# A change to a kernel

A Trainium2 kernel in raw Bass. Each change is traced through the code before it is run; then its result is given, and at the end why.

## The inputs

From the reference program:

~~~python
kernel_name = 'mk_vit_tower_cls_d1_tok_img1024_r4_055836'
~~~

The reference program's inputs, by name, type and shape:

~~~text
x: float32 [32, 3, 96, 96]
cls_tok: float32 [1, 1, 256]
L0_tok_cls_token: float32 [1, 1, 256]
L0_tok_cls_pos_embedding: float32 [1, 1, 256]
L0_tok_ln1_g: float32 [768]
L0_tok_ln1_b: float32 [768]
L0_tok_W: float32 [768, 256]
L0_tok_bias: float32 [256]
L0_tok_ln2_g: float32 [256]
L0_tok_ln2_b: float32 [256]
L0_attn_wq: float32 [256, 256]
L0_attn_bq: float32 [256]
L0_attn_wk: float32 [256, 256]
L0_attn_bk: float32 [256]
L0_attn_wv: float32 [256, 256]
L0_attn_bv: float32 [256]
L0_attn_wo: float32 [256, 256]
L0_attn_bo: float32 [256]
L0_attn_wfq: float32 [256, 256]
L0_attn_bfq: float32 [256]
L0_attn_wfg: float32 [256, 256]
L0_attn_bfg: float32 [256]
L0_attn_up: float32 [16, 1, 16]
L0_attn_uz: float32 [16, 1, 16]
L0_ffn_gate_w: float32 [256, 8]
L0_ffn_gate_b: float32 [8]
L0_ffn_expert_w: float32 [8, 256, 512]
L0_ffn_expert_b: float32 [8, 512]
L0_ffn_out_w: float32 [512, 256]
L0_ffn_out_b: float32 [256]
~~~

## The kernel

This version passes the check below. Parts that the changes do not touch are left out, as marked.

~~~python
import numpy as np
import concourse.bass as bass
from concourse import mybir
from concourse.alu_op_type import AluOpType as ALU
from contextlib import ExitStack
F32 = mybir.dt.float32
F32R = mybir.dt.float32r
U32 = mybir.dt.uint32
ACT = mybir.ActivationFunctionType
AX = mybir.AxisListType
BATCH, CH, IMG, PATCH = 32, 3, 96, 16
GRID = IMG // PATCH
DIM = 256
PDIM = CH * PATCH * PATCH
KC = DIM // 128
PC = PDIM // 128
SEQ = GRID * GRID + 2
HEADS, HD = 16, 16
HH = HEADS // 2
EXPERTS, HID = 8, 512
HC = HID // 128
IMGS = 3
TOK = IMGS * SEQ
TILES = -(-BATCH // IMGS)
EPS = 1e-5
# ... lines 26 to 39 stand in the diff
            return es.enter_context(nc.sbuf_tensor(name, shape, dt))
        def sem(name):
            return es.enter_context(nc.semaphore(name))
        cst = sb("cst", [128, C_END])
        col = sb("col", [128, L_END])
        row = sb("row", [TOK, R_END])
        head4 = sb("head4", [4, DIM])
        wp = sb("wp", [128, PC, DIM])
# ... lines 48 to 63 stand in the diff
        bias1 = sb("bias1", [TOK, DIM])
        extra = sb("extra", [TOK, DIM])
        bias_o = sb("bias_o", [TOK, DIM])
        nhalf = sb("nhalf", [TOK, 1])
# ... lines 68 to 76 left out
        xT_lo = sb("xT_lo", [128, PC, TOK], F32R)
        y = sb("y", [TOK, DIM])
        st2 = sb("st2", [TOK, 6])
        mv2 = sb("mv2", [TOK, 2])
# ... lines 81 to 87 stand in the diff
        mv3 = sb("mv3", [TOK, 2])
# ... lines 89 to 108 left out
        epz = sb("epz", [TOK, 2 * HEADS])
        epz1 = sb("epz1", [TOK, HEADS])
        rp = sb("rp", [TOK, HEADS])
# ... lines 112 to 126 stand in the diff
        st4 = sb("st4", [TOK, 6])
# ... lines 128 to 134 left out
        top = sb("top", [TOK, 8])
        topi = sb("topi", [TOK, 8], U32)
        topf = sb("topf", [TOK, 1])
# ... lines 138 to 145 stand in the diff
        pe_pos = cst[0:TOK, C_PE:C_PE + DIM]
        patch_mask = cst[0:TOK, C_MASK:C_MASK + 1]
        iota8 = cst[0:TOK, C_IOTA:C_IOTA + EXPERTS]
        sel4 = cst[0:4, C_SEL:C_SEL + TOK]
# ... lines 150 to 166 stand in the diff
                eng.wait_ge(semaphore, n)
# ... lines 168 to 176 left out
        def wait_apart(eng, semaphore, n, settled):
            if not isinstance(n, int):
                eng.wait_ge(settled, 1)
            eng.wait_ge(semaphore, n)
        def half(t, n):
            return t[:, n * HH:(n + 1) * HH]
        def to_keys(t, n):
# ... lines 184 to 189 stand in the diff
            iteration(2, True, True, True)
# ... lines 191 to 197 left out
        def _(sync):
            sync.dma_start(xt[:], x[0:TOK, :]).then_inc(done["ld_x"], 16)
            sync.dma_start(wp[:], w_patch).then_inc(done["ld_wp"], 16)
            sync.wait_ge(done["xn"], 1)
# ... lines 202 to 218 stand in the diff
                    for hd in range(HH):
                        part = slice(hd * HD, (hd + 1) * HD)
# ... lines 221 to 223 left out
                    if not (isinstance(i, int) and i >= TILES - 2):
                        patches = x[bass.ds((i + 2) * TOK, TOK), :]
# ... lines 226 to 229 left out
                    for g in range(IMGS):
                        for par in range(2):
# ... lines 232 to 237 stand in the diff
            run(sync, iteration)
            sync.wait_ge(done["stored"], 16 * TILES)
        @block.gpsimd
        def _(pool):
# ... lines 242 to 244 left out
            pool.memset(v_s[:], 0.0).then_inc(done["zeros"], 1)
            pool.memset(k_bd[:].bitcast(F32), 0.0).then_inc(done["zeros"], 1)
            pool.wait_ge(done["nhalf"], 1)
            def rstd(out_ap, in_ap, ready, result, n):
# ... lines 249 to 258 stand in the diff
                        pool.tensor_tensor(half(sd, n), half(sc, n), to_keys(smax, n), ALU.subtract)\
                            .then_inc(done["sd"], 1)
# ... lines 261 to 266 left out
                if a:
                    pool.wait_ge(done["q_hi"], i + 1)
# ... lines 269 to 274 stand in the diff
                    if isinstance(i, int) and i == 0:
                        pool.wait_ge(done["bias_o"], 1)
# ... lines 277 to 282 stand in the diff
                    pool.tensor_tensor(res[:], acc[:, 0, :], acc[:, 1, :], ALU.add).then_inc(done["res"], 1)
            run(pool, iteration)
        @block.scalar
        def _(act):
# ... lines 287 to 308 stand in the diff
                    free(act, done["mm_y"], tile)
                act.copy(flat(xT_hi[:, 3 * n:3 * n + 3, :]), bank[n][:, 0:3 * TOK]).then_inc(done["xT_hi"], 1)
            def iteration(i, a, b, c):
                first = isinstance(i, int) and i == 0
                def exponentials():
                    for n in range(2):
                        act.wait_ge(done["sd"], 2 * (i - 1) + n + 1)
                        if n == 0:
                            free(act, done["pr"], 2 * (i - 1))
                        act.activation(half(ex, n), half(sd, n), ACT.Exp).then_inc(done["ex"], 1)
# ... lines 319 to 324 stand in the diff
                if c:
                    act.wait_ge(done["mm_uT"], i - 1)
                    free(act, done["mm_f"], 4 * (i - 2))
                    act.copy(flat(uT_hi[:]), bank[2][:, 0:KC * TOK]).then_inc(done["uT_hi"], 1)
                if b:
                    for n in range(2):
                        act.wait_ge(done["mm_g"], 2 * (i - 1) + n + 1)
                        if n == 0:
                            free(act, done["sc"], 2 * (i - 1))
# ... lines 334 to 347 stand in the diff
                    for which, result in ((0, "qt"), (1, "kt")):
                        act.copy(qk[:, which], bank[1][0:TOK, which * DIM:(which + 1) * DIM]).then_inc(done[result], 1)
# ... lines 350 to 371 left out
                if a:
# ... lines 373 to 375 left out
                    for m in range(KC):
                        ins = act.activation(k[:, m, :], bank[1][:, (KC + m) * TOK:(KC + m + 1) * TOK], ACT.Identity,
                                             bias=bk4[:, m:m + 1], scale=0.25)
                    ins.then_inc(done["k"], 1)
                if a:
                    act.wait_ge(done["k"], i + 1)
                    free(act, done["k_bd"], 16 * HH * i)
                    act.copy(k_s[:, 0], k[:]).then_inc(done["k_hi"], 1)
# ... lines 384 to 390 stand in the diff
                        if n == 0:
                            free(act, done["mm_ctx"], i - 1)
                        act.copy(flat(pT[:, n * HH // 2:(n + 1) * HH // 2, :]), bank[6 + n][0:PAIR, 0:HH // 2 * TOK])\
                            .then_inc(done["pT"], 1)
# ... lines 395 to 400 left out
                if a:
                    act.wait_ge(done["mm_cT"], i + 1)
                    for m in range(KC):
                        ins = act.activation(cth[:, m, :], bank[1][:, m * TOK:(m + 1) * TOK], ACT.Tanh, bias=bf[:, m:m + 1])
                    ins.then_inc(done["cth"], 1)
# ... lines 406 to 419 stand in the diff
            def mm3(o, left, right):
                last = len(left) - 1
                for n, ((lh, ll), (rh, rl)) in enumerate(zip(left, right)):
                    pe.matmul(o, lh, rh, start=(n == 0), stop=False)
# ... lines 424 to 458 stand in the diff
                for j in range(3):
                    ins = pe.transpose(bank[n][:, j * TOK:(j + 1) * TOK],
                                       xn[:, (3 * n + j) * 128:(3 * n + j + 1) * 128], idtok)
                ins.then_inc(done["mm_xT"], 1)
            def iteration(i, a, b, c):
                first = isinstance(i, int) and i == 0
                hT = [(hT_hi[:, j, :], hT_lo[:, j, :]) for j in range(KC)]
                uT = [(uT_hi[:, j, :], uT_lo[:, j, :]) for j in range(KC)]
                def transpose(o, tokens, result):
                    for j in range(KC):
                        ins = pe.transpose(o[:, j * TOK:(j + 1) * TOK], tokens[:, j * 128:(j + 1) * 128], idtok)
                    if result:
                        ins.then_inc(result, 1)
                def experts(*which):
                    for e in which:
                        n = e // 2
                        ins = mm3(bank[2 + n % 2][0:TOK, (e % 2) * DIM:(e % 2 + 1) * DIM], uT,
                                  [(fold_hi[:, e, j, :], fold_lo[:, e, j, :]) for j in range(KC)])
# ... lines 477 to 494 stand in the diff
                    transpose(bank[2], un, done["mm_uT"])
# ... lines 496 to 510 left out
                if c:
                    pe.wait_ge(done["uT_lo"], i - 1)
                    pe.wait_ge(done["sq"], 2 * i if b else 2 * TILES)
                    if isinstance(i, int) and i == 2:
                        pe.wait_ge(done["fold_lo"], EXPERTS)
                    mm3(bank[7][0:TOK, DIM:DIM + EXPERTS], uT,
                        [(gate_hi[:, j, :], gate_lo[:, j, :]) for j in range(KC)]).then_inc(done["mm_lg"], 1)
# ... lines 518 to 525 stand in the diff
                if c:
# ... lines 527 to 533 stand in the diff
                        .then_inc(done["mm_qk"], 1)
                if a:
                    mm3(bank[0][0:TOK, 0:DIM], hT, [(wa_hi[:, WV, j, :], wa_lo[:, WV, j, :]) for j in range(KC)])\
                        .then_inc(done["mm_v"], 1)
                if c:
                    pe.wait_ge(done["hot"], i - 1)
                    pe.transpose(bank[7][0:EXPERTS, 0:TOK], hot[:], idtok).then_inc(done["mm_hotT"], 1)
                if a:
                    pe.wait_ge(done["kt"], i + 1)
# ... lines 543 to 555 stand in the diff
                        for j in range(HH // 2):
                            pair = flat(pr[:, (n * HH + 2 * j):(n * HH + 2 * j + 2), :])
                            ins = pe.transpose(bank[6 + n][0:PAIR, j * TOK:(j + 1) * TOK], pair, idtok)
                        ins.then_inc(done["mm_pT"], 1)
                if a:
# ... lines 561 to 566 stand in the diff
                        .then_inc(done["mm_c"], 1)
                if b:
                    pe.wait_ge(done["pT"], 2 * i)
                    pe.wait_ge(done["v_bd"], 6 * 16 * i)
                    for j in range(HH):
                        part = (j % 4) * 2 * HD
# ... lines 573 to 578 left out
                if a:
                    pe.wait_ge(done["k"], i + 1)
                    pe.wait_ge(done["craw"], i + 1)
# ... lines 582 to 587 stand in the diff
                    if c:
                        pe.wait_ge(done["biases"], i - 1)
# ... lines 590 to 592 left out
                if a:
                    pe.wait_ge(done["cth"], i + 1)
                    for j in range(KC):
                        ins = pe.matmul(bank[4][0:TOK, DIM:DIM + 2 * HEADS], cth[:, j, :], upz[:, j, :],
                                        start=(j == 0), stop=(j == KC - 1))
                    ins.then_inc(done["mm_pz"], 1)
                if a and has_next(i):
                    transpose_patches(1, i + 1)
# ... lines 601 to 606 stand in the diff
            def stats(in_ap, st, s_st, mv, s_mv, ve, s_ve, n, between=None):
# ... lines 608 to 630 left out
            dve.tensor_scalar(bk4[:], col[:, L_BK:L_BK + KC], 0.25, None, ALU.mult).then_inc(done["bias_cols"], 1)
# ... lines 632 to 634 left out
            dve.wait_ge(done["ld_wp"], 16)
            for j in range(PC):
# ... lines 637 to 670 stand in the diff
            def split_lo(t_lo, t_hi, psum, s_hi, n, result):
                dve.wait_ge(s_hi, n)
                dve.tensor_tensor(t_lo, psum, t_hi.bitcast(F32), ALU.subtract).then_inc(result, 1)
# ... lines 674 to 676 left out
            def iteration(i, a, b, c):
                first = isinstance(i, int) and i == 0
                def experts(n, only=None):
                    if only is None or only == 2 * n:
                        dve.wait_ge(done["mm_f"], 4 * (i - 2) + n + 1)
                    for e in (2 * n, 2 * n + 1) if only is None else (only,):
                        psum = bank[2 + n % 2][0:TOK, (e % 2) * DIM:(e % 2 + 1) * DIM]
                        which = 1 if e in (3, 5, 7) else 0
                        before = acc[:, which, :]
                        if e == 0:
# ... lines 687 to 693 stand in the diff
                                                 ALU.mult, ALU.add).then_inc(done["acc"], 1)
# ... lines 695 to 712 left out
                        maxima(0)
# ... lines 714 to 719 stand in the diff
                if a:
                    dve.wait_ge(done["mm_y"], i + 1)
                    dve.tensor_tensor(y[:], bank[0][0:TOK, 0:DIM], bias1[:], ALU.add).then_inc(done["y"], 1)
# ... lines 723 to 752 left out
                if c:
                    wait_apart(dve, done["logit"], i - 1, done["ve1"])
# ... lines 755 to 765 stand in the diff
# ... lines 766 to 791 left out
                if a:
                    dve.wait_ge(done["k_hi"], i + 1)
                    dve.tensor_tensor(k_s[:, 1], k[:], k_s[:, 0].bitcast(F32), ALU.subtract).then_inc(done["k_lo"], 1)
                if c:
                    experts(1, 3)
# ... lines 797 to 807 stand in the diff
                    dve.wait_ge(done["mm_o"], i)
                    dve.wait_ge(done["h_res"], i)
                    dve.tensor_tensor(h2[:], bank[5][0:TOK, 0:DIM], h_res[:], ALU.add).then_inc(done["h2"], 1)
# ... lines 811 to 827 left out
                if a:
                    dve.wait_ge(done["spn"], i + 1)
                    dve.tensor_copy(sp4[:, 0:2 * HEADS], sp[:]).then_inc(done["sp_hi"], 1)
                    dve.wait_ge(done["sp_hi"], i + 1)
                    dve.tensor_tensor(sp4[:, 2 * HEADS:4 * HEADS], sp[:], sp4[:, 0:2 * HEADS].bitcast(F32), ALU.subtract)\
# ... lines 833 to 843 stand in the diff
    yy, xx = np.meshgrid(np.arange(GRID), np.arange(GRID), indexing="ij")
    yo = yy.reshape(-1)[:, None].astype(np.float32) * omega[None]
    xo = xx.reshape(-1)[:, None].astype(np.float32) * omega[None]
    pe = np.concatenate((np.sin(xo), np.cos(xo), np.sin(yo), np.cos(yo)), axis=1)
    for g in range(IMGS):
        c[g * SEQ + 2:(g + 1) * SEQ, C_PE:C_PE + DIM] = pe
        c[g * SEQ + 2:(g + 1) * SEQ, C_MASK] = 1.0
        c[0, C_SEL + g * SEQ + 2:C_SEL + (g + 1) * SEQ] = 1.0
# ... lines 852 to 863 stand in the diff
    t = {k: np.asarray(v) for k, v in inputs.items()}
    f = np.float32
    x = t["x"].reshape(BATCH, CH, GRID, PATCH, GRID, PATCH).transpose(0, 2, 4, 1, 3, 5).reshape(BATCH, GRID * GRID, PDIM)
    xr = np.zeros((TILES * IMGS, SEQ, PDIM), f)
    xr[:BATCH, 2:] = x
    def chunks(w):
        return w.reshape(-1, 128, *w.shape[1:]).swapaxes(0, 1)
    def patch_order(w):
        return w.reshape(PATCH * PATCH, CH, *w.shape[1:]).swapaxes(0, 1).reshape(PDIM, *w.shape[1:])
    cols = np.zeros((128, L_END), f)
    cols[:, L_G1:L_G1 + PC] = chunks(patch_order(t["L0_tok_ln1_g"]))
    cols[:, L_B1:L_B1 + PC] = chunks(patch_order(t["L0_tok_ln1_b"]))
    for at, name in ((L_BQ, "bq"), (L_BK, "bk"), (L_BFQ, "bfq"), (L_BFG, "bfg"), (L_BV, "bv")):
        cols[:, at:at + KC] = chunks(t["L0_attn_" + name])
    upz = np.zeros((DIM, 2 * HEADS), f)
    for hd in range(HEADS):
# ... lines 880 to 883 left out
    cols[:, L_EB:L_EB + HC * EXPERTS] = chunks(np.ascontiguousarray(t["L0_ffn_expert_b"].T)).reshape(128, -1)
    rows = np.concatenate([t["L0_tok_bias"], t["L0_tok_ln2_g"], t["L0_attn_bo"], t["L0_ffn_out_b"],
                           t["L0_ffn_gate_b"]])[None]
# ... lines 887 to 896 stand in the diff
    arrays = {k: np.ascontiguousarray(v) for k, v in arrays.items()}
# ... lines 898 to 902 left out
~~~

## The check

Each version is built for the chip and then run in the instruction-level simulator with its race detector on. The run must end, and the outputs must be finite and agree with the reference within bounds. A version can fail by a data race, a semaphore race, a deadlock, NaN or inf, wrong values, a read of memory that it has not written, or a refusal by the build. The simulator fills memory that was never written with NaN and refuses most reads of bytes that still belong to an earlier tile.

## Change 1, to the kernel above

~~~diff
--- before.py
+++ after.py
@@ -26,14 +26,14 @@
 PAIR = 2 * SEQ
 HALF = HH * SEQ
 ROOT2 = float(np.sqrt(2.0))
-C_ID, C_PE, C_J, C_MASK, C_IOTA, C_SEL = 0, 128, 384, 992, 993, 1001
+C_ID, C_PE, C_MASK, C_IOTA, C_SEL = 0, 128, 384, 385, 393
 C_END = C_SEL + TOK
 L_G1, L_B1, L_BQ, L_BK, L_BFQ, L_BFG, L_BV = 0, 6, 12, 14, 16, 18, 20
 L_UPZ, L_GATE, L_EB = 22, 86, 102
 L_END = L_EB + HC * EXPERTS
 R_BIAS, R_G2, R_BO, R_OB, R_GB = 0, 256, 512, 768, 1024
 R_END = 1032
-def vit_tower(nc, x, w_patch, w_attn, w_exp, w_out, consts, cols, rows, heads4, out):
+def vit_tower(nc, x, w_patch, w_attn, w_exp, w_out, consts, j_values, cols, rows, heads4, out):
     es = ExitStack()
     with es:
         def sb(name, shape, dt=F32):
@@ -48,16 +48,19 @@
         wp_hi = sb("wp_hi", [128, PC, DIM], F32R)
         wp_lo = sb("wp_lo", [128, PC, DIM], F32R)
         wa = sb("wa", [128, 6, KC, DIM])
+        wa_lo = sb("wa_lo", [128, 6, KC, DIM], F32R)
         wa_hi = sb("wa_hi", [128, 6, KC, DIM], F32R)
-        wa_lo = sb("wa_lo", [128, 6, KC, DIM], F32R)
         WQ, WK, WV, WFQ, WO, WFG = range(6)
         gate_hi = sb("gate_hi", [128, KC, EXPERTS], F32R)
         gate_lo = sb("gate_lo", [128, KC, EXPERTS], F32R)
-        wexp = sb("wexp", [128, HC, 4, DIM])
+        wexp = sb("wexp", [128, 2, HC, DIM])
+        wexp_hi = sb("wexp_hi", [128, 2, HC, DIM], F32R)
+        wexp_lo = sb("wexp_lo", [128, 2, HC, DIM], F32R)
         wout = sb("wout", [128, HC, DIM])
+        wout_hi = sb("wout_hi", [128, HC, DIM], F32R)
+        wout_lo = sb("wout_lo", [128, HC, DIM], F32R)
         fold_hi = sb("fold_hi", [128, EXPERTS, KC, DIM], F32R)
         fold_lo = sb("fold_lo", [128, EXPERTS, KC, DIM], F32R)
-        fold_bias = sb("fold_bias", [EXPERTS, DIM])
         fbias_hi = sb("fbias_hi", [EXPERTS, DIM], F32R)
         fbias_lo = sb("fbias_lo", [EXPERTS, DIM], F32R)
         jmat = sb("jmat", [4 * HEADS, HEADS * SEQ], F32R)
@@ -81,7 +84,7 @@
         ve2 = sb("ve2", [TOK, 1])
         rs2 = sb("rs2", [TOK, 1])
         gamma2 = sb("gamma2", [TOK, DIM])
-        yg = sb("yg", [TOK, DIM])
+        yg = y
         h = sb("h", [TOK, DIM])
         h_res = sb("h_res", [TOK, DIM])
         st3 = sb("st3", [TOK, 6])
@@ -112,15 +115,16 @@
         sp = sb("sp", [TOK, 2 * HEADS])
         sp4 = sb("sp4", [TOK, 4 * HEADS], F32R)
         spT = sb("spT", [4 * HEADS, TOK], F32R)
-        sq = sb("sq", [TOK, HEADS, SEQ])
-        sc = sb("sc", [TOK, HEADS, SEQ])
+        sq, sc = (wp[:].rearrange("p k d -> p (k d)")[0:TOK, n * HEADS * SEQ:(n + 1) * HEADS * SEQ]
+                  .rearrange("p (h t) -> p h t", h=HEADS) for n in range(2))
         smax = sb("smax", [TOK, HEADS])
         sd = sb("sd", [TOK, HEADS, SEQ])
-        ex = sb("ex", [TOK, HEADS, SEQ])
+        ex = sd
         ssum = sb("ssum", [TOK, HEADS])
         rsum = sb("rsum", [TOK, HEADS])
         pr = sb("pr", [TOK, HEADS, SEQ])
-        pT = sb("pT", [PAIR, HH, TOK])
+        pT = wa[:].rearrange("p w k d -> p (w k d)")[0:PAIR, 2 * HC * DIM:2 * HC * DIM + HH * TOK]\
+            .rearrange("p (j t) -> p j t", j=HH)
         ctx_hi = sb("ctx_hi", [128, KC, TOK], F32R)
         ctx_lo = sb("ctx_lo", [128, KC, TOK], F32R)
         h2 = sb("h2", [TOK, DIM])
@@ -138,8 +142,9 @@
         hot = sb("hot", [TOK, EXPERTS])
         hotT = sb("hotT", [EXPERTS, TOK], F32R)
         acc = sb("acc", [TOK, 2, DIM])
-        biases = sb("biases", [TOK, DIM])
+        biases = wp[:].rearrange("p k d -> p (k d)")[0:TOK, 2 * HEADS * SEQ:2 * HEADS * SEQ + DIM]
         res = sb("res", [TOK, DIM])
+        fold_bias = res[0:EXPERTS]
         bank = [es.enter_context(nc.psum_tensor(f"bank{i}", [128, 512], F32)) for i in range(8)]
         ident = cst[:, C_ID:C_ID + 128]
         idtok = cst[0:TOK, C_ID:C_ID + TOK]
@@ -150,17 +155,17 @@
         upz = col[:, L_UPZ:L_UPZ + KC * 2 * HEADS].rearrange("p (k n) -> p k n", k=KC)
         gate = col[:, L_GATE:L_GATE + KC * EXPERTS].rearrange("p (k n) -> p k n", k=KC)
         ebT = col[:, L_EB:L_EB + HC * EXPERTS].rearrange("p (k n) -> p k n", k=HC)
-        done = {name: sem("s_" + name) for name in """ld_cst ld_col ld_row ld_head4 ld_wp ld_wa ld_wout
-            zeros nhalf bias_cols wp_hi wp_lo wa_hi wa_lo gate_hi gate_lo jmat
+        done = {name: sem("s_" + name) for name in """ld_cst ld_col ld_row ld_head4 ld_wp ld_wa ld_wout ld_j
+            zeros nhalf bias_cols wp_hi wp_lo wa_hi wa_lo wb_lo gate_hi gate_lo jmat
             mm_bias1 mm_bias_o mm_extra mm_fb bias1 bias_o extra gamma2 fold_bias fbias_hi fbias_lo
-            mm_fold fold_hi fold_lo
+            wexp_hi wexp_lo wout_hi wout_lo mm_fold fold_hi fold_lo table
             ld_x st1 mv1 ve1 rs1 xn mm_xT xT_hi xT_lo mm_y y st2 mv2 ve2 rs2 yg h h_res
             st3 mv3 ve3 rs3 hn mm_hT hT_hi hT_lo mm_qk qt kt q q_hi q_lo q_bd mm_k k k_hi k_lo k_bd
             mm_v v_s v_bd gsum glo_hi glo_lo mm_c craw mm_cT cth mm_pz epz epz1 rp sps spn sp_hi sp_lo mm_spT spT
             mm_g mm_s sq sc smax sd ex ssum rsum pr mm_pT pT mm_ctx ctx_hi ctx_lo mm_o h2
             st4 mv4 ve4 rs4 un mm_uT uT_hi uT_lo mm_lg logit top topi topf hot mm_f acc
             mm_hotT hotT mm_fbias biases res stored""".split()}
-        ld_wexp = [sem(f"s_ld_wexp{n}") for n in range(2)]
+        ld_wexp = [sem(f"s_ld_wexp{n}") for n in range(EXPERTS // 2)]
         block = es.enter_context(nc.Block())
         def free(eng, semaphore, n):
             if not (isinstance(n, int) and n <= 0):
@@ -184,6 +189,15 @@
             return half(t, n).unsqueeze(2).to_broadcast([TOK, HH, SEQ])
         def has_next(i):
             return not (isinstance(i, int) and i >= TILES - 1)
+        def pair_weights(n):
+            if n % 2 == 0:
+                return wexp[:]
+            return wa[:].rearrange("p w k d -> p (w k d)")[:, 0:2 * HC * DIM].rearrange("p (e j d) -> p e j d", e=2, j=HC)
+        def fold_at(i, place):
+            if not isinstance(i, int):
+                return ()
+            return {(0, "projected"): (0,), (0, "patches"): (1,), (0, "end"): (2, 3), (1, "patch product"): (4,),
+                    (1, "projected"): (5,), (1, "patches"): (6,), (1, "end"): (7,)}.get((i, place), ())
         def run(eng, iteration):
             iteration(0, True, False, False)
             iteration(1, True, True, False)
@@ -202,17 +216,16 @@
             sync.dma_start(xt[:], x[TOK:2 * TOK, :]).then_inc(done["ld_x"], 16)
             sync.dma_start(wa[:], w_attn).then_inc(done["ld_wa"], 16)
             def load_experts(n):
-                if n >= 2:
-                    sync.wait_ge(done["mm_fold"], 2 * n - 2)
-                at = 2 * (n % 2)
-                sync.dma_start(wexp[:, :, at:at + 2, :], w_exp[:, :, 2 * n:2 * n + 2, :]).then_inc(ld_wexp[n % 2], 16)
-            load_experts(0)
-            load_experts(1)
+                if n == 1:
+                    sync.wait_ge(done["wa_lo"], 3)
+                    sync.wait_ge(done["wb_lo"], 3)
+                elif n > 1:
+                    sync.wait_ge(done["wexp_lo"], 2 * n - 2)
+                sync.dma_start(pair_weights(n), w_exp[:, 2 * n:2 * n + 2]).then_inc(ld_wexp[n], 16)
+            for n in range(3):
+                load_experts(n)
             def iteration(i, a, b, c):
                 if a:
-                    if isinstance(i, int) and i == 0:
-                        load_experts(2)
-                        load_experts(3)
                     if isinstance(i, int) and i == 0:
                         sync.wait_ge(done["zeros"], 3)
                     sync.wait_ge(done["k_lo"], i + 1)
@@ -232,6 +245,8 @@
                             sync.dma_start(v_bd[par * SEQ:(par + 1) * SEQ, g, :],
                                            v_s[g * SEQ:(g + 1) * SEQ, par].rearrange("p a b d -> p (a b d)"))\
                                 .then_inc(done["v_bd"], 16)
+                if isinstance(i, int) and i == 0:
+                    load_experts(3)
                 if c:
                     sync.wait_ge(done["res"], i - 1)
                     sync.dma_start(out[bass.ds((i - 2) * TOK, TOK), :], res[:]).then_inc(done["stored"], 16)
@@ -249,10 +264,27 @@
                 pool.wait_ge(ready, n)
                 pool.tensor_tensor(out_ap, in_ap, nhalf[:], ALU.pow).then_inc(result, 1)
             rstd(rs1[:], ve1[:], done["ve1"], done["rs1"], 1)
+            def expert_lo(e):
+                pool.wait_ge(done["wexp_hi"], e + 1)
+                pool.tensor_tensor(wexp_lo[:, e % 2], pair_weights(e // 2)[:, e % 2], wexp_hi[:, e % 2].bitcast(F32), ALU.subtract)\
+                    .then_inc(done["wexp_lo"], 1)
+            def fold(i, place):
+                for e in fold_at(i, place):
+                    if e + 2 < EXPERTS:
+                        expert_lo(e + 2)
             def iteration(i, a, b, c):
                 if a:
                     rstd(rs2[:], ve2[:], done["ve2"], done["rs2"], i + 1)
                     rstd(rs3[:], ve3[:], done["ve3"], done["rs3"], i + 1)
+                if isinstance(i, int) and i == 0:
+                    pool.wait_ge(done["mm_bias_o"], 1)
+                    for j in (WFQ, WO, WFG):
+                        pool.wait_ge(done["wa_hi"], j + 1)
+                        pool.tensor_tensor(wa_lo[:, j], wa[:, j], wa_hi[:, j].bitcast(F32), ALU.subtract)\
+                            .then_inc(done["wb_lo"], 1)
+                    expert_lo(0)
+                    expert_lo(1)
+                fold(i, "patch product")
                 if b:
                     for n in range(2):
                         pool.wait_ge(done["smax"], 2 * (i - 1) + n + 1)
@@ -269,6 +301,8 @@
                     pool.tensor_tensor(q_lo[:], q[:], q_hi[:].bitcast(F32), ALU.subtract).then_inc(done["q_lo"], 1)
                     if has_next(i):
                         rstd(rs1[:], ve1[:], done["ve1"], done["rs1"], i + 2)
+                fold(i, "projected")
+                fold(i, "patches")
                 if b:
                     rstd(rs4[:], ve4[:], done["ve4"], done["rs4"], i)
                 if a:
@@ -277,6 +311,7 @@
                     pool.wait_ge(done["h"], i + 1)
                     free(pool, done["h2"], i)
                     pool.tensor_tensor(h_res[:], h[:], bias_o[:], ALU.add).then_inc(done["h_res"], 1)
+                fold(i, "end")
                 if c:
                     pool.wait_ge(done["acc"], EXPERTS * (i - 1))
                     free(pool, done["stored"], 16 * (i - 2))
@@ -287,22 +322,38 @@
             act.dma_start(col[:], cols).then_inc(done["ld_col"], 16)
             act.dma_start(row[:], rows.to_broadcast([TOK, R_END])).then_inc(done["ld_row"], 16)
             act.dma_start(head4[:], heads4).then_inc(done["ld_head4"], 16)
+            act.dma_start(sd[0:4 * HEADS].rearrange("p h t -> p (h t)"), j_values).then_inc(done["ld_j"], 16)
             act.dma_start(wout[:], w_out).then_inc(done["ld_wout"], 16)
+            act.wait_ge(done["nhalf"], 1)
+            act.activation(epz[:, 0:1], nhalf[:], ACT.Exp).then_inc(done["table"], 1)
             act.wait_ge(done["ld_col"], 16)
             act.wait_ge(done["ld_wp"], 16)
             for j in range(PC):
                 act.activation(wp_hi[:, j, :], wp[:, j, :], ACT.Copy,
                                scale=col[:, L_G1 + j:L_G1 + j + 1]).then_inc(done["wp_hi"], 1)
-            act.wait_ge(done["ld_wa"], 16)
-            for j in range(6):
-                act.copy(wa_hi[:, j], wa[:, j]).then_inc(done["wa_hi"], 1)
-            act.copy(gate_hi[:], gate).then_inc(done["gate_hi"], 1)
-            act.wait_ge(done["ld_cst"], 16)
-            act.copy(jmat[:], cst[0:4 * HEADS, C_J:C_J + HEADS * SEQ]).then_inc(done["jmat"], 1)
-            def fold_hi_part(e0, e1):
-                for e in range(e0, e1):
+            def rest_of_weights():
+                act.wait_ge(done["ld_wa"], 16)
+                for j in range(6):
+                    act.copy(wa_hi[:, j], wa[:, j]).then_inc(done["wa_hi"], 1)
+                act.copy(gate_hi[:], gate).then_inc(done["gate_hi"], 1)
+                act.wait_ge(done["ld_j"], 16)
+                act.copy(jmat[:], sd[0:4 * HEADS].rearrange("p h t -> p (h t)")).then_inc(done["jmat"], 1)
+                act.wait_ge(done["ld_wout"], 16)
+                act.copy(wout_hi[:], wout[:]).then_inc(done["wout_hi"], 1)
+                expert_hi(0)
+                expert_hi(1)
+            def expert_hi(e):
+                act.wait_ge(ld_wexp[e // 2], 16)
+                if e >= 2:
+                    act.wait_ge(done["mm_fold"], e - 1)
+                    act.wait_ge(done["wexp_lo"], e - 1)
+                act.copy(wexp_hi[:, e % 2], pair_weights(e // 2)[:, e % 2]).then_inc(done["wexp_hi"], 1)
+            def fold(i, place):
+                for e in fold_at(i, place):
                     act.wait_ge(done["mm_fold"], e + 1)
                     act.copy(fold_hi[:, e].rearrange("p k d -> p (k d)"), bank[2 + e % 2][:, :]).then_inc(done["fold_hi"], 1)
+                    if e + 2 < EXPERTS:
+                        expert_hi(e + 2)
             def patches_hi(n, tile):
                 act.wait_ge(done["mm_xT"], 2 * tile + n + 1)
                 if n == 0:
@@ -319,6 +370,7 @@
                 if first:
                     patches_hi(0, 0)
                     patches_hi(1, 0)
+                    rest_of_weights()
                 if b:
                     act.wait_ge(done["mm_spT"], i)
                     act.copy(spT[:], bank[7][0:4 * HEADS, 0:TOK]).then_inc(done["spT"], 1)
@@ -334,14 +386,12 @@
                         act.activation(flat(sq[:, n * HH:(n + 1) * HH, :]), bank[6 + n][0:TOK, 0:HALF], ACT.Square)\
                             .then_inc(done["sq"], 1)
                 if isinstance(i, int) and i < 2:
-                    if b:
-                        exponentials()
-                    fold_hi_part(4 * i, 4 * i + 4)
+                    fold(i, "patch product")
                 if a:
                     act.wait_ge(done["mm_hT"], i + 1)
                     free(act, done["mm_v"], i)
                     act.copy(flat(hT_hi[:]), bank[0][:, 0:KC * TOK]).then_inc(done["hT_hi"], 1)
-                if b and not (isinstance(i, int) and i < 2):
+                if b:
                     exponentials()
                 if a:
                     act.wait_ge(done["mm_qk"], i + 1)
@@ -384,7 +434,8 @@
                 if c:
                     act.wait_ge(done["mm_fbias"], i - 1)
                     free(act, done["res"], i - 2)
-                    act.copy(biases[:], bank[5][0:TOK, 0:DIM]).then_inc(done["biases"], 1)
+                    act.copy(biases, bank[5][0:TOK, 0:DIM]).then_inc(done["biases"], 1)
+                fold(i, "projected")
                 if b:
                     for n in range(2):
                         act.wait_ge(done["mm_pT"], 2 * (i - 1) + n + 1)
@@ -406,14 +457,18 @@
                 if a:
                     if has_next(i):
                         patches_hi(0, i + 1)
+                    fold(i, "patches")
                     act.wait_ge(done["mm_pz"], i + 1)
                     act.activation(epz[:], bank[4][0:TOK, DIM:DIM + 2 * HEADS], ACT.Exp, scale=-1.0).then_inc(done["epz"], 1)
                     if has_next(i):
                         patches_hi(1, i + 1)
+                    if first:
+                        act.wait_ge(done["zeros"], 3)
                     for part, t in enumerate((q_hi, q_lo)):
                         for j in range(KC):
                             ins = act.copy(diag(q_bd, KC * part + j), images(t.bitcast(F32), j))
                     ins.then_inc(done["q_bd"], 1)
+                fold(i, "end")
             run(act, iteration)
         @block.tensor
         def _(pe):
@@ -424,35 +479,38 @@
                     pe.matmul(o, lh, rl, start=False, stop=False)
                     ins = pe.matmul(o, ll, rh, start=False, stop=(n == last))
                 return ins
-            pe.wait_ge(done["ld_col"], 16)
-            pe.wait_ge(done["ld_wp"], 16)
-            for j in range(PC):
-                ins = pe.matmul(bank[4][0:TOK, 0:DIM], col[:, L_B1 + j:L_B1 + j + 1].to_broadcast([128, TOK]),
-                                wp[:, j, :], start=(j == 0), stop=(j == PC - 1))
-            ins.then_inc(done["mm_bias1"], 1)
-            pe.wait_ge(done["ld_cst"], 16)
-            pe.wait_ge(done["ld_head4"], 16)
-            pe.matmul(bank[6][0:TOK, 0:DIM], sel4, head4[:], start=True, stop=True).then_inc(done["mm_extra"], 1)
-            pe.wait_ge(done["ld_wa"], 16)
-            for j in range(KC):
-                ins = pe.matmul(bank[5][0:TOK, 0:DIM], col[:, L_BV + j:L_BV + j + 1].to_broadcast([128, TOK]),
-                                wa[:, WO, j, :], start=(j == 0), stop=(j == KC - 1))
-            ins.then_inc(done["mm_bias_o"], 1)
-            pe.wait_ge(done["ld_wout"], 16)
-            for j in range(HC):
-                ins = pe.matmul(bank[7][0:EXPERTS, 0:DIM], ebT[:, j, :], wout[:, j, :],
-                                start=(j == 0), stop=(j == HC - 1))
-            ins.then_inc(done["mm_fb"], 1)
-            def fold(e0, e1):
-                for e in range(e0, e1):
-                    pe.wait_ge(ld_wexp[e // 2 % 2], 16 * (e // 4 + 1))
+            def fixed_terms():
+                pe.wait_ge(done["ld_col"], 16)
+                pe.wait_ge(done["ld_wp"], 16)
+                for j in range(PC):
+                    ins = pe.matmul(bank[4][0:TOK, 0:DIM], col[:, L_B1 + j:L_B1 + j + 1].to_broadcast([128, TOK]),
+                                    wp[:, j, :], start=(j == 0), stop=(j == PC - 1))
+                ins.then_inc(done["mm_bias1"], 1)
+                pe.wait_ge(done["ld_head4"], 16)
+                pe.matmul(bank[6][0:TOK, 0:DIM], sel4, head4[:], start=True, stop=True).then_inc(done["mm_extra"], 1)
+            def biases_through():
+                pe.wait_ge(done["ld_wa"], 16)
+                for j in range(KC):
+                    ins = pe.matmul(bank[5][0:TOK, 0:DIM], col[:, L_BV + j:L_BV + j + 1].to_broadcast([128, TOK]),
+                                    wa[:, WO, j, :], start=(j == 0), stop=(j == KC - 1))
+                ins.then_inc(done["mm_bias_o"], 1)
+                pe.wait_ge(done["ld_wout"], 16)
+                for j in range(HC):
+                    ins = pe.matmul(bank[7][0:EXPERTS, 0:DIM], ebT[:, j, :], wout[:, j, :],
+                                    start=(j == 0), stop=(j == HC - 1))
+                ins.then_inc(done["mm_fb"], 1)
+            def fold(i, place):
+                for e in fold_at(i, place):
+                    if e == 0:
+                        pe.wait_ge(done["wout_lo"], 1)
+                    pe.wait_ge(done["wexp_lo"], e + 1)
                     if e >= 2:
                         pe.wait_ge(done["fold_lo"], e - 1)
                     for m in range(KC):
-                        for j in range(HC):
-                            ins = pe.matmul(bank[2 + e % 2][:, m * DIM:(m + 1) * DIM],
-                                            wexp[:, j, e % 4, m * 128:(m + 1) * 128], wout[:, j, :],
-                                            start=(j == 0), stop=(j == HC - 1))
+                        part = slice(m * 128, (m + 1) * 128)
+                        ins = mm3(bank[2 + e % 2][:, m * DIM:(m + 1) * DIM],
+                                  [(wexp_hi[:, e % 2, j, part], wexp_lo[:, e % 2, j, part]) for j in range(HC)],
+                                  [(wout_hi[:, j, :], wout_lo[:, j, :]) for j in range(HC)])
                     ins.then_inc(done["mm_fold"], 1)
             def transpose_patches(n, tile):
                 pe.wait_ge(done["xn"], tile + 1)
@@ -477,18 +535,23 @@
                         if e % 2:
                             ins.then_inc(done["mm_f"], 1)
                 if first:
+                    pe.wait_ge(done["ld_cst"], 16)
                     transpose_patches(0, 0)
                     transpose_patches(1, 0)
+                    fixed_terms()
                     pe.wait_ge(done["wp_lo"], PC)
                 if a:
                     pe.wait_ge(done["xT_lo"], 2 * (i + 1))
                     mm3(bank[0][0:TOK, 0:DIM], [(xT_hi[:, j, :], xT_lo[:, j, :]) for j in range(PC)],
                         [(wp_hi[:, j, :], wp_lo[:, j, :]) for j in range(PC)]).then_inc(done["mm_y"], 1)
+                if first:
+                    biases_through()
                 if b:
                     if isinstance(i, int) and i == 1:
                         pe.wait_ge(done["extra"], 1)
                         pe.wait_ge(done["fold_bias"], 1)
-                    wait_apart(pe, done["sp_lo"], i, done["jmat"])
+                        pe.wait_ge(done["jmat"], 1)
+                    wait_apart(pe, done["sp_lo"], i, done["wout_lo"])
                     pe.transpose(bank[7][0:4 * HEADS, 0:TOK], sp4[:].bitcast(F32), idtok).then_inc(done["mm_spT"], 1)
                 if c:
                     pe.wait_ge(done["un"], i - 1)
@@ -518,8 +581,7 @@
                     experts(0, 1)
                     free(pe, done["acc"], EXPERTS * (i - 2))
                     experts(2)
-                if isinstance(i, int) and i < 2:
-                    fold(4 * i, 4 * i + 4)
+                fold(i, "patch product")
                 if a:
                     pe.wait_ge(done["hn"], i + 1)
                     transpose(bank[0], hn, done["mm_hT"])
@@ -527,7 +589,7 @@
                     experts(3)
                 if a:
                     if first:
-                        pe.wait_ge(done["wa_lo"], 6)
+                        pe.wait_ge(done["wa_lo"], 3)
                     pe.wait_ge(done["hT_lo"], i + 1)
                     mm3(bank[1][0:TOK, 0:2 * DIM].rearrange("p (w d) -> p w d", w=2), hT,
                         [(wa_hi[:, WQ:WK + 1, j, :], wa_lo[:, WQ:WK + 1, j, :]) for j in range(KC)])\
@@ -543,13 +605,14 @@
                     transpose(bank[1], qk[:, 0], None)
                     transpose(bank[1][:, KC * TOK:], qk[:, 1], done["mm_k"])
                 if c:
+                    pe.wait_ge(done["acc"], EXPERTS * (i - 2) + 2)
+                    experts(4)
+                fold(i, "projected")
+                if c:
                     pe.wait_ge(done["hotT"], i - 1)
                     pe.matmul(bank[5][0:TOK, 0:DIM], hotT[:], fbias_hi[:], start=True, stop=False)
                     pe.matmul(bank[5][0:TOK, 0:DIM], hotT[:], fbias_lo[:], start=False, stop=True)\
                         .then_inc(done["mm_fbias"], 1)
-                if c:
-                    pe.wait_ge(done["acc"], EXPERTS * (i - 2) + 2)
-                    experts(4)
                 if b:
                     for n in range(2):
                         pe.wait_ge(done["pr"], 2 * (i - 1) + n + 1)
@@ -561,6 +624,8 @@
                     pe.wait_ge(done["v_s"], i + 1)
                     pe.wait_ge(done["q_lo"], i + 1)
                     pe.wait_ge(done["glo_lo"], i + 1)
+                    if first:
+                        pe.wait_ge(done["wb_lo"], 3)
                     mm3(bank[0][0:TOK, 0:DIM], [(q_hi[:, j, :], q_lo[:, j, :]) for j in range(KC)] +
                         [tuple(t[:, j].rearrange("p g t -> p (g t)") for t in (glo_hi, glo_lo)) for j in range(KC)],
                         [(wa_hi[:, which, j, :], wa_lo[:, which, j, :]) for which in (WFQ, WFG) for j in range(KC)])\
@@ -582,6 +647,7 @@
                     transpose(bank[1], craw, done["mm_cT"])
                     if has_next(i):
                         transpose_patches(0, i + 1)
+                    fold(i, "patches")
                 if c:
                     experts(5)
                 if b:
@@ -601,6 +667,7 @@
                 if c:
                     pe.wait_ge(done["acc"], EXPERTS * (i - 2) + 4)
                     experts(6, 7)
+                fold(i, "end")
             run(pe, iteration)
         @block.vector
         def _(dve):
@@ -637,34 +704,37 @@
                 dve.wait_ge(done["wp_hi"], j + 1)
                 dve.scalar_tensor_tensor(wp_lo[:, j, :], wp[:, j, :], col[:, L_G1 + j:L_G1 + j + 1],
                                          wp_hi[:, j, :].bitcast(F32), ALU.mult, ALU.subtract).then_inc(done["wp_lo"], 1)
-            dve.wait_ge(done["ld_row"], 16)
-            dve.wait_ge(done["mm_bias1"], 1)
-            dve.tensor_tensor(bias1[:], bank[4][0:TOK, 0:DIM], row[:, R_BIAS:R_BIAS + DIM], ALU.add)\
-                .then_inc(done["bias1"], 1)
-            dve.wait_ge(done["mm_extra"], 1)
-            dve.tensor_tensor(extra[:], bank[6][0:TOK, 0:DIM], pe_pos, ALU.add).then_inc(done["extra"], 1)
-            dve.tensor_scalar(gamma2[:], row[:, R_G2:R_G2 + DIM], patch_mask, None, ALU.mult).then_inc(done["gamma2"], 1)
+            def fixed_terms():
+                dve.wait_ge(done["ld_row"], 16)
+                dve.wait_ge(done["ld_cst"], 16)
+                dve.tensor_scalar(gamma2[:], row[:, R_G2:R_G2 + DIM], patch_mask, None, ALU.mult).then_inc(done["gamma2"], 1)
+                dve.wait_ge(done["mm_bias1"], 1)
+                dve.tensor_tensor(bias1[:], bank[4][0:TOK, 0:DIM], row[:, R_BIAS:R_BIAS + DIM], ALU.add)\
+                    .then_inc(done["bias1"], 1)
+                dve.wait_ge(done["mm_extra"], 1)
+                dve.tensor_tensor(extra[:], bank[6][0:TOK, 0:DIM], pe_pos, ALU.add).then_inc(done["extra"], 1)
             def rest_of_weights():
-                dve.wait_ge(done["ld_wa"], 16)
-                for j in range(6):
+                for j in (WQ, WK, WV):
                     dve.wait_ge(done["wa_hi"], j + 1)
                     dve.tensor_tensor(wa_lo[:, j], wa[:, j], wa_hi[:, j].bitcast(F32), ALU.subtract)\
                         .then_inc(done["wa_lo"], 1)
-                dve.wait_ge(done["gate_hi"], 1)
-                dve.tensor_tensor(gate_lo[:], gate, gate_hi[:].bitcast(F32), ALU.subtract).then_inc(done["gate_lo"], 1)
                 dve.wait_ge(done["mm_bias_o"], 1)
                 dve.tensor_tensor(bias_o[:], bank[5][0:TOK, 0:DIM], row[:, R_BO:R_BO + DIM], ALU.add)\
                     .then_inc(done["bias_o"], 1)
+            def weights_of_stage_c():
                 dve.wait_ge(done["mm_fb"], 1)
-                dve.tensor_tensor(fold_bias[:], bank[7][0:EXPERTS, 0:DIM], row[0:EXPERTS, R_OB:R_OB + DIM], ALU.add)\
+                dve.tensor_tensor(fold_bias, bank[7][0:EXPERTS, 0:DIM], row[0:EXPERTS, R_OB:R_OB + DIM], ALU.add)\
                     .then_inc(done["fold_bias"], 1)
+                dve.wait_ge(done["wout_hi"], 1)
+                dve.tensor_tensor(wout_lo[:], wout[:], wout_hi[:].bitcast(F32), ALU.subtract).then_inc(done["wout_lo"], 1)
                 dve.wait_ge(done["fold_bias"], 1)
-                dve.tensor_copy(fbias_hi[:], fold_bias[:]).then_inc(done["fbias_hi"], 1)
+                dve.tensor_copy(fbias_hi[:], fold_bias).then_inc(done["fbias_hi"], 1)
                 dve.wait_ge(done["fbias_hi"], 1)
-                dve.tensor_tensor(fbias_lo[:], fold_bias[:], fbias_hi[:].bitcast(F32), ALU.subtract)\
+                dve.tensor_tensor(fbias_lo[:], fold_bias, fbias_hi[:].bitcast(F32), ALU.subtract)\
                     .then_inc(done["fbias_lo"], 1)
-            def fold_lo_part(e0, e1):
-                for e in range(e0, e1):
+                dve.tensor_tensor(gate_lo[:], gate, gate_hi[:].bitcast(F32), ALU.subtract).then_inc(done["gate_lo"], 1)
+            def fold(i, place):
+                for e in fold_at(i, place):
                     dve.wait_ge(done["fold_hi"], e + 1)
                     o, hi = (t[:, e].rearrange("p k d -> p (k d)") for t in (fold_lo, fold_hi))
                     dve.tensor_tensor(o, bank[2 + e % 2][:, :], hi.bitcast(F32), ALU.subtract).then_inc(done["fold_lo"], 1)
@@ -687,7 +757,7 @@
                             before = h2[:]
                         elif e == 3:
                             dve.wait_ge(done["biases"], i - 1)
-                            before = biases[:]
+                            before = biases
                         else:
                             dve.wait_ge(done["acc"], EXPERTS * (i - 2) + (e if e <= 2 else e - 1))
                         dve.scalar_tensor_tensor(acc[:, which, :], psum, hot[:, e:e + 1], before,
@@ -714,6 +784,7 @@
                 if first:
                     patches_lo(0, 0)
                     patches_lo(1, 0)
+                    fixed_terms()
                     dve.wait_ge(done["bias1"], 1)
                     dve.wait_ge(done["extra"], 1)
                     dve.wait_ge(done["gamma2"], 1)
@@ -755,11 +826,12 @@
                     dve.max(top[:], logit[:]).then_inc(done["top"], 1)
                 if first:
                     rest_of_weights()
-                if isinstance(i, int) and i < 2:
-                    fold_lo_part(4 * i, 4 * i + 4)
+                fold(i, "patch product")
                 if a:
                     split_lo(flat(hT_lo[:]), flat(hT_hi[:]), bank[0][:, 0:KC * TOK], done["hT_hi"], i + 1,
                              done["hT_lo"])
+                if first:
+                    weights_of_stage_c()
                 if c:
                     wait_apart(dve, done["top"], i - 1, done["ve1"])
                     dve.max_index(topi[:], top[:], logit[:]).then_inc(done["topi"], 1)
@@ -797,11 +869,13 @@
                 if a:
                     if has_next(i):
                         normalise(xn[:], xt[:], mv1, rs1, done["rs1"], i + 2, done["xn"])
+                fold(i, "projected")
                 if b:
                     split_lo(flat(ctx_lo[:]), flat(ctx_hi[:]), bank[4][:, 0:KC * TOK], done["ctx_hi"], i,
                              done["ctx_lo"])
                 if a and has_next(i):
                     patches_lo(0, i + 1)
+                fold(i, "patches")
                 if c:
                     experts(2)
                 if b:
@@ -833,11 +907,13 @@
                         .then_inc(done["sp_lo"], 1)
                 if b:
                     normalise(un[:], h2[:], mv4, rs4, done["rs4"], i, done["un"])
+                fold(i, "end")
                 if c:
                     experts(3)
             run(dve, iteration)
 def _constants():
     c = np.zeros((128, C_END), np.float32)
+    jm = np.zeros((4 * HEADS, HEADS * SEQ), np.float32)
     c[:, C_ID:C_ID + 128] = np.eye(128)
     omega = np.arange(DIM // 4, dtype=np.float32) / np.float32(DIM // 4 - 1)
     omega = (np.float32(1.0) / np.float32(10000.0) ** omega).astype(np.float32)
@@ -852,12 +928,12 @@
         c[1, C_SEL + g * SEQ] = 1.0
         c[2:4, C_SEL + g * SEQ + 1] = 1.0
     for hd in range(HEADS):
-        at = slice(C_J + hd * SEQ, C_J + (hd + 1) * SEQ)
+        at = slice(hd * SEQ, (hd + 1) * SEQ)
         for part in range(2):
-            c[2 * HEADS * part + hd, at] = np.arange(SEQ)
-            c[2 * HEADS * part + HEADS + hd, at] = 1.0
+            jm[2 * HEADS * part + hd, at] = np.arange(SEQ)
+            jm[2 * HEADS * part + HEADS + hd, at] = 1.0
     c[:, C_IOTA:C_IOTA + EXPERTS] = np.arange(EXPERTS)
-    return c
+    return c, jm
 def kernel(**inputs):
     import concourse.bacc as bacc
     from concourse.bass_utils import run_bass_kernel_spmd
@@ -887,10 +963,11 @@
     heads4 = np.concatenate([t["L0_tok_ln2_b"][None], t["cls_tok"][0], t["L0_tok_cls_token"][0],
                              t["L0_tok_cls_pos_embedding"][0]])
     w_attn = np.stack([chunks(t["L0_attn_" + n]) for n in ("wq", "wk", "wv", "wfq", "wo", "wfg")], axis=1)
-    w_exp = t["L0_ffn_expert_w"].transpose(2, 0, 1).reshape(HC, 128, EXPERTS, DIM).transpose(1, 0, 2, 3)
+    w_exp = t["L0_ffn_expert_w"].transpose(2, 0, 1).reshape(HC, 128, EXPERTS, DIM).transpose(1, 2, 0, 3)
+    consts, jm = _constants()
     arrays = {
         "x_in": xr.reshape(TILES * TOK, PDIM), "w_patch": chunks(patch_order(t["L0_tok_W"])), "w_attn": w_attn,
-        "w_exp": w_exp, "w_out": chunks(t["L0_ffn_out_w"]), "consts": _constants(), "cols": cols, "rows": rows,
+        "w_exp": w_exp, "w_out": chunks(t["L0_ffn_out_w"]), "consts": consts, "j_values": jm, "cols": cols, "rows": rows,
         "heads4": heads4,
     }
     nc = bacc.Bacc("TRN2", target_bir_lowering=False, num_devices=1)
~~~

### Trace

1. Hunks, in order.
 - Constants: `C_J` goes, `C_SEL` is 393; new argument `j_values`.
 - Buffers: `wexp` becomes two slots, with `wexp_hi/lo`, `wout_hi/lo`; `yg = y`; `sq`, `sc`, `biases` view `wp`; `ex = sd`; `pT` views `wa`; `fold_bias` views `res`.
 - Semaphores: nine more, four of them in `ld_wexp`.
 - Helpers: `pair_weights`, `fold_at`.
 - Sync: loads of pairs 0 to 2 early, pair 3 after iteration 0.
 - Pool: `wb_lo`, `expert_lo`. Act: `j_values` load into `sd`, early Exp, `rest_of_weights`, `expert_hi`, spread `fold`, `exponentials()` after `hT_hi`.
 - PE: `fixed_terms`, `biases_through`, split-precision fold in banks 2 and 3. DVE: moved setup, spread `fold`.
 - Host: `w_exp` transposed to expert-major, `jm` separate.

2. Space and shapes. Added: `wexp` trio 24576 against 16384 bytes, `wout_hi/lo` 8192, so +16384. Removed: `fold_bias`, `yg`, `biases` 3072; `sq`, `sc`, `ex` 7296; `pT` 3648; `cst` 2432; total 16448. The sum falls by 64 bytes. Views: TOK=114, `sq` 0..608, `sc` 608..1216, `biases` 1216..1472 of 1536 in `wp`. `pT` is 2048..2960 of 3072 in `wa`. `sd[0:64]` flattens to 608, as `jm` does. The semaphores total 139, under the 256 on the core that the Trainium skill's overview gives, of which some are reserved. The dictionary order of `arrays` matches the signature; the call itself is left out.

3. Expert layout. `transpose(1, 2, 0, 3)` gives [128, E, HC, DIM]; `w_exp[:, 2n:2n+2]` is [128,2,4,256], matching both forms of `pair_weights`. Expert 4 reads pair 2 in `wexp`, expert 6 pair 3 in `wa`.

4. Can a load land on live weights? Pair 1 overwrites `wa` 0..2047, matrices WQ to WFQ. Sync waits `wa_lo` 3 and `wb_lo` 3; those waits cover the DVE and Pool reads, and Act's copies came first through `wa_hi`. PE reads only `wa[:, WO]`, outside that range. Pair 2 waits `wexp_lo` 2, pair 3 `wexp_lo` 4; each implies `wexp_hi` of the same experts. So no raw weights are lost.

5. `pT` over WO and WFG: the raw readers are Act, Pool and the PE matmul `mm_bias_o`. PE takes `pe.wait_ge(done["wb_lo"], 3)` before the first `mm_c`, and Act's first `pT` write waits `mm_pT` at i=1, later on PE. The mm_bias_o matmul is earlier on PE, and the Trainium skill's TensorE page says matmuls complete in program order. Closed.

6. `wp` views: `wp` is read by Act (`wp_hi`), DVE (`wp_lo`) and PE (`fixed_terms`). PE passes `wp_lo` 6 before `mm_y`; `sq` at i=1 waits `mm_g`, after that. `sc` and `biases` come later still.

7. `ex = sd`: formerly Act's `free(act, done["pr"], ...)` protected `ex`. Now Pool overwrites it when it writes `sd`, waiting only on `smax`. Is DVE's or Pool's read of the previous `ex` done? In iteration i Pool runs `rstd(rs4...)`, waiting `ve4` at i. That follows `h2`, `mm_o`, `ctx_hi`, `mm_ctx`, `pT`, `mm_pT`, and PE's wait on both halves of `pr`. `pr` needs `rsum`, hence `ssum`. Pool's next `sd` write, in iteration i+1, is behind that wait. For the first write, `smax` follows `mm_s`, after PE's `done["jmat"]` wait, so Act has read the J table. The in-place Exp has identical input and output positions. The missing-wait suspicion fails.

8. `yg = y`: the lines that form `yg` and `h` are left out. What is visible: `y` is written by DVE after `mm_y`, and Pool gets `h` and `ve2` through semaphores. An elementwise in-place step is consistent with this; no printed line reads `y` after `yg`.

9. `fold_bias = res[0:EXPERTS]`: DVE writes it and reads it for `fbias_hi/lo` in iteration 0. Pool's `res` first comes at i=2, after `acc` 8, a later DVE increment. `mm_fbias` is reached on PE after `fold_lo` 8, later on DVE than `fbias_lo`. `gate_lo` has lost its `gate_hi` wait, but `wout_hi` is a later Act copy than `gate_hi`; the Trainium skill's PSUM page calls the ScalarE queue strict FIFO, and DVE has waited on `wout_hi`.

10. Fold slots. `expert_hi(e)` waits `mm_fold` e-1 and `wexp_lo` e-1 before replacing the slot of e-2: both readers are finished. `expert_lo(e)` waits `wexp_hi` e+1, thus `mm_fold` e-1 as well. PE's fold e waits `wexp_lo` e+1 and `fold_lo` e-1, so bank 2+e%2 has been read by Act and DVE. Two halves share a bank, but m=0 is complete before m=1 starts, so the cleared bits do no harm.

11. Deadlock, iteration 0. PE: transposes, `fixed_terms`, `mm_y`, `biases_through`, then waits `hn`. DVE reaches `hn` through Pool's `rs2`, `rs3`, both ahead of Pool's new block. Act's `rest_of_weights` needs `ld_wa`, `ld_j`, `ld_wout`, `ld_wexp[0]`, all issued without waiting on Act. Pool does `wb_lo` and experts 0 and 1; DVE does `wa_lo`, `hT_lo`, `wout_lo`. PE then folds 0 after `mm_k`. Act copies it and runs `expert_hi(2)` with pair 1 loaded; Pool's `expert_lo(2)` sits after `q_lo` and `rs1`, so `xn` for tile 1 is not held. Fold 1 needs `wexp_lo` 2 and follows `transpose_patches(0, 1)`. Act's fold 1 follows `cth` and `patches_hi(0, 1)`, both already fed. At the end folds 2 and 3 need `wexp_lo` 3, 4 and `fold_lo` 1, 2, already produced.

12. Iteration 1. Fold 4 needs `wexp_lo` 5 and `fold_lo` 3, from the previous end blocks. Pool waits `wexp_hi` 7 before `sd`; Act gives it after `sq` and `mm_fold` 5, needing neither `sd` nor `hT`. `ld_wexp[3]` waits only `wexp_lo` 4. Moving the exponentials behind `hT_hi` gives the order later tiles already use. Folds 5, 6, 7 need `wexp_lo` 6, 7, 8, and `expert_lo(7)` is at "projected". No cycle.

13. At i=2, bank 2 is taken by `mm_uT` after `un` 1. DVE issues `un` in iteration 1 after `fold_lo` 7 of expert 6, bank 2's last. Bank 3's expert 7 is covered by `pe.wait_ge(done["fold_lo"], EXPERTS)` before experts run.

14. Setup banks 4 to 7: `bias1` precedes `y`; `extra` and `fold_bias` are waited at i=1; `bias_o` precedes `hT_lo`. `ld_cst` is waited before the first transpose. The new Exp writes `epz` before its normal producer on the same engine. `wait_apart` uses `wout_lo`, which reaches 1.

15. Numerics: three products per fold term drop only the lo-lo part; the other matmuls already use that split.

16. Weighing: no printed line leads to a fault. The riskiest new access is Pool's `sd` write over `ex`, closed by the `rs4` wait. What stays unseen is the `yg`/`h` block and the hidden uses of the new views. The forecast is a pass.

Verdict before the run: it passes the check (chance of passing: 83 in 100).

### Result

The version passed the check.

## Why change 1 passed

A near version was refused by the build:

~~~text
AssertionError: ran out of SBUF while allocating tensor pT (dt.float32[76, 8, 114]); need 3648B, have 320B (base=229024, top=229344)
  line 972, in kernel: vit_tower(nc, *args)
  line 127, in vit_tower: pT = sb("pT", [PAIR, HH, TOK])
  line 40, in sb: return es.enter_context(nc.sbuf_tensor(name, shape, dt))
~~~

From that version to this one (the hunks that bear on the fault; 5 others are left out):

~~~diff
--- before.py
+++ after.py
@@ -54,5 +54,5 @@
         gate_hi = sb("gate_hi", [128, KC, EXPERTS], F32R)
         gate_lo = sb("gate_lo", [128, KC, EXPERTS], F32R)
-        wexp = sb("wexp", [128, 4, HC, DIM])
+        wexp = sb("wexp", [128, 2, HC, DIM])
         wexp_hi = sb("wexp_hi", [128, 2, HC, DIM], F32R)
         wexp_lo = sb("wexp_lo", [128, 2, HC, DIM], F32R)
@@ -62,5 +62,4 @@
         fold_hi = sb("fold_hi", [128, EXPERTS, KC, DIM], F32R)
         fold_lo = sb("fold_lo", [128, EXPERTS, KC, DIM], F32R)
-        fold_bias = sb("fold_bias", [EXPERTS, DIM])
         fbias_hi = sb("fbias_hi", [EXPERTS, DIM], F32R)
         fbias_lo = sb("fbias_lo", [EXPERTS, DIM], F32R)
@@ -86,5 +85,5 @@
         rs2 = sb("rs2", [TOK, 1])
         gamma2 = sb("gamma2", [TOK, DIM])
-        yg = sb("yg", [TOK, DIM])
+        yg = y
         h = sb("h", [TOK, DIM])
         h_res = sb("h_res", [TOK, DIM])
@@ -125,5 +124,6 @@
         rsum = sb("rsum", [TOK, HEADS])
         pr = sb("pr", [TOK, HEADS, SEQ])
-        pT = sb("pT", [PAIR, HH, TOK])
+        pT = wa[:].rearrange("p w k d -> p (w k d)")[0:PAIR, 2 * HC * DIM:2 * HC * DIM + HH * TOK]\
+            .rearrange("p (j t) -> p j t", j=HH)
         ctx_hi = sb("ctx_hi", [128, KC, TOK], F32R)
         ctx_lo = sb("ctx_lo", [128, KC, TOK], F32R)
@@ -143,6 +143,7 @@
         hotT = sb("hotT", [EXPERTS, TOK], F32R)
         acc = sb("acc", [TOK, 2, DIM])
-        biases = sb("biases", [TOK, DIM])
+        biases = wp[:].rearrange("p k d -> p (k d)")[0:TOK, 2 * HEADS * SEQ:2 * HEADS * SEQ + DIM]
         res = sb("res", [TOK, DIM])
+        fold_bias = res[0:EXPERTS]
         bank = [es.enter_context(nc.psum_tensor(f"bank{i}", [128, 512], F32)) for i in range(8)]
         ident = cst[:, C_ID:C_ID + 128]
@@ -190,7 +191,7 @@
             return not (isinstance(i, int) and i >= TILES - 1)
         def pair_weights(n):
-            if n == 2:
-                return wa.rearrange("p w k d -> p (w k d)")[:, 0:2 * HC * DIM].rearrange("p (e j d) -> p e j d", e=2, j=HC)
-            return wexp[:, 2 * (n % 3):2 * (n % 3) + 2]
+            if n % 2 == 0:
+                return wexp[:]
+            return wa[:].rearrange("p w k d -> p (w k d)")[:, 0:2 * HC * DIM].rearrange("p (e j d) -> p e j d", e=2, j=HC)
         def fold_at(i, place):
             if not isinstance(i, int):
@@ -215,11 +216,13 @@
             sync.dma_start(xt[:], x[TOK:2 * TOK, :]).then_inc(done["ld_x"], 16)
             sync.dma_start(wa[:], w_attn).then_inc(done["ld_wa"], 16)
-            for n in range(EXPERTS // 2):
-                if n == 2:
+            def load_experts(n):
+                if n == 1:
                     sync.wait_ge(done["wa_lo"], 3)
                     sync.wait_ge(done["wb_lo"], 3)
-                if n == 3:
-                    sync.wait_ge(done["wexp_lo"], 2)
+                elif n > 1:
+                    sync.wait_ge(done["wexp_lo"], 2 * n - 2)
                 sync.dma_start(pair_weights(n), w_exp[:, 2 * n:2 * n + 2]).then_inc(ld_wexp[n], 16)
+            for n in range(3):
+                load_experts(n)
             def iteration(i, a, b, c):
                 if a:
~~~

Space is the tight place. This version ends 64 bytes per partition below the kernel it started from, although it adds `wexp_hi`, `wexp_lo`, `wout_hi` and `wout_lo`. The near version's message puts the limit in the builder: `need 3648B, have 320B`, 3328 short at `pT`. There `wexp` still has four expert slots (16384 bytes), and `fold_bias`, `yg`, `pT` and `biases` have their own storage. `wexp = sb("wexp", [128, 2, HC, DIM])` gives back 8192 bytes, the four views 1024 + 1024 + 3648 + 1024: 14912 in all, 10240 of it allocated before `pT`.

That space is paid for by reuse, which the code's waits keep in order. Pair 1 enters `wa` only after `wa_lo` 3 and `wb_lo` 3; each later pair waits for `sync.wait_ge(done["wexp_lo"], 2 * n - 2)`. `pT` starts at element 2048 of `wa`, where the pair ends. PE's wait for `wb_lo` 3 precedes the matmuls that lead to the first `pT` write. `biases` takes 1216 to 1472 of `wp`'s 1536, beyond `sq` and `sc`. The message shows only the lack of space; that removing one of these waits would race is not run.

On a chip. No chip run of this version is shown, and a pass in the simulator leaves that open.

The trace in hindsight. The forecast was right. Step 2 decided the point that refused the near version: its total of 64 bytes saved recounts correctly. Steps 4 to 7 and 9 close the reuse as far as the printed lines show it.

Step 1 is false in "four of them in `ld_wexp`": of the nine more, seven are new names and two are in `ld_wexp`, which grows from two to four. Step 10 is false in "m=0 is complete before m=1 starts": the TensorE page has the drain overlap the next matmul; what holds is that writes land in program order. Step 12's "waits only `wexp_lo` 4" is short: sync reaches that load only after iteration 0's waits, such as `sync.wait_ge(done["k_lo"], i + 1)`. Step 15 is false in "the other matmuls already use that split": `mm_pz` and `mm_bias1` are single products, and `mm_fbias` is two.

Step 8 rested on left-out lines for `yg` and `h`. The pass settles that doubt, and the unseen uses of the views, for the simulator.

To carry over. When a kernel makes room by turning buffers into views of weight storage, total the bytes of all tensors against the passing version, then find for each view the wait that covers the last reader of the old bytes.
